# A change to a kernel

A Trainium2 kernel in Tile for eight cores. Each change is traced through the code before it is run; then its result is given, and at the end why.

## The kernel

This version passes the check below. Lines that stand in the diff are not repeated here, as marked.

~~~python
import numpy as np
import ml_dtypes
import concourse.bass as bass
import concourse.tile as tile
from concourse import mybir
from concourse.libnrt import (
    PhysicalAddress,
    get_dma_mask_from_physical,
    logical_to_physical_core_id,
)
F32 = mybir.dt.float32
BF16 = mybir.dt.bfloat16
F16 = mybir.dt.float16
ACT = mybir.ActivationFunctionType
ALU = mybir.AluOpType
AX = mybir.AxisListType
NCORE = 8
NIMG = 8
T = 198
NTOK = NIMG * T
NT = 13
D = 192
HEADS = 12
M16 = 1536.0
def input_shard_spec():
    return {"x": (("core_a", "core_b", "hbm"), None, None, None)}
def _tables():
    ident = np.eye(128, dtype=np.float32)
    inv = 1.0 / 10000.0 ** (np.arange(0, 16, 2, dtype=np.float32) / 16.0)
    fr = np.arange(T, dtype=np.float32)[:, None] * inv[None, :]
    fr = np.repeat(fr, 2, axis=-1)
    blk = np.concatenate([np.cos(fr).T, np.sin(fr).T], 0)
    cs = np.tile(blk, (4, 2)).astype(np.float32)
    dup = np.zeros((128, 128), np.float32)
    for h in range(4):
        for a in range(32):
# ... lines 37 to 201 stand in the diff
                        dst = xT[:, :, t0:t0 + 196].rearrange("p (c i) (y q) -> p c i q y", i=2, y=14)
# ... lines 203 to 221 stand in the diff
            nc.vector.bn_aggr(mv[:r], st[:r])
            u = sp.tile([128, 1], F32, name="u1")
# ... lines 224 to 270 stand in the diff
                        lhsT=ke[g][b:b + 32, h // 4, n * T + hf * 99:n * T + hf * 99 + 99],
                        rhs=qe[g][b:b + 32, h // 4, n * T:(n + 1) * T],
# ... lines 273 to 381 stand in the diff
                    if r == 0:
                        if p == 0:
                            cc.wait_entry_barrier(synchronizes=[])
                        tot = 0
# ... lines 386 to 437 stand in the diff
~~~

## The check

Each version is built for the chip and then run in the instruction-level simulator with its race detector on. The run must end, and the outputs must be finite and agree with the reference within bounds. A version can fail by a data race, a semaphore race, a deadlock, NaN or inf, wrong values, a read of memory that it has not written, or a refusal by the build. The simulator fills memory that was never written with NaN and refuses most reads of bytes that still belong to an earlier tile. Tile gives a tile its slot at its first write; tiles of one tag take their slots in the order in which the code first writes them, while other ready work may be reordered; a deadlock over slots is found when the kernel is built. The race detector takes semaphore waits and drains, with what follows from them, as order. Queue order serves between TensorE's matmuls and transposes, except in the row-tile case below; on another engine it does not order a compute instruction's write after an earlier compute instruction's read, whatever the distance. It also counts as data races, when nothing orders them, two engines on one PSUM bank and 32-partition quadrant, reads included; two matmuls from different row tiles of one tiling mode into one bank and quadrant; and two Pool instructions in which different Q7 cores both read or both write the same 16 partitions, the cores being counted from each operand's start partition. A wait on an engine's compute instruction covers its earlier compute instructions. Most reads of SBUF or PSUM bytes last written under another tensor's name are refused, padding included.

## Change 1, to the kernel above

~~~diff
--- before.py
+++ after.py
@@ -37,165 +37,175 @@
             for b in range(32):
                 if a % 16 == b % 16:
                     dup[h * 32 + a, h * 32 + b] = 1.0
-    sel = np.zeros((128, NTOK), np.float32)
+    sel = np.zeros((3, NTOK), np.float32)
     for i in range(NIMG):
         sel[0, i * T] = 1.0
         sel[1, i * T + 1] = 1.0
         sel[2, i * T + 2:(i + 1) * T] = 1.0
-    bf = np.concatenate([ident, dup, sel], 1).astype(ml_dtypes.bfloat16)
-    return bf, ident.astype(np.float16), cs
+    bf = np.concatenate([ident, dup], 1).astype(ml_dtypes.bfloat16)
+    return bf, sel.astype(ml_dtypes.bfloat16), ident.astype(np.float16), cs
+def rows(t):
+    return min(128, NTOK - t * 128)
 def kernel(tc, ins, outs):
     nc = tc.nc
     ins = {k: v[tuple(slice(None) for _ in v.shape)] for k, v in ins.items()}
     x = ins["x"]
     out = outs[0][:, :, :].flatten_outer_dims()
-    tb, t16, tcs = _tables()
+    tb, tsel, t16, tcs = _tables()
     tb_d = nc.inline_tensor(tb, name="tab_bf")
+    sel_d = nc.inline_tensor(tsel, name="tab_sel")
     t16_d = nc.inline_tensor(t16, name="tab_f16")
     cs_d = nc.inline_tensor(tcs, name="tab_cs")
+    recv = nc.dram_tensor("recv_rows", [(NCORE - 1) * NTOK, D], BF16)
+    PIECES = [(0, 4), (4, 8), (8, 11), (11, 13)]
     with tc.tile_pool(name="const", bufs=1) as cp, \
-            tc.tile_pool(name="ework", bufs=2) as ewp, \
+            tc.tile_pool(name="patch", bufs=1) as xp, \
+            tc.tile_pool(name="work", bufs=2) as wp, \
+            tc.tile_pool(name="ffn", bufs=3) as fp, \
             tc.tile_pool(name="small", bufs=6) as sp, \
-            tc.tile_pool(name="psum", bufs=8, space=bass.MemoryType.PSUM) as pp:
-        patch_pool = tc.tile_pool(name="patch", bufs=1)
-        xp = patch_pool.__enter__()
-        obuf = cp.tile([128, NT, D], BF16, name="obuf")
-        recv = cp.tile([128, NCORE - 1, NT, D], BF16, name="recv")
-        def bank(shape, dt, name):
-            t = pp.tile([128, 2048 // mybir.dt.size(dt)], dt, tag="bank", name=name)
-            return t
-        xg = []
+            tc.tile_pool(name="psum", bufs=1, space=bass.MemoryType.PSUM) as pp:
+        TAGS = {"s": 3, "pv": 1, "ug": 2, "m": 2}
+        def bank(dt, name, tag):
+            return pp.tile([128, 2048 // mybir.dt.size(dt)], dt, tag=tag, bufs=TAGS[tag], name=name)
         PG = [(0, 3), (3, 6), (6, 8)]
-        for g, (ia, ib) in enumerate(PG):
-            P = (ib - ia) * 42
-            xt_ = xp.tile([P, 16 * 224], BF16, name=f"xg{g}")
-            eng = nc.sync if g % 2 == 0 else nc.scalar
-            eng.dma_start(
-                out=xt_[:],
-                in_=x[ia:ib].rearrange("n c (py pi) w -> (n c py) (pi w)", pi=16),
-            )
-            xg.append(xt_)
-        tabs = cp.tile([128, 256 + NTOK], BF16, name="tabs")
-        nc.gpsimd.dma_start(out=tabs[:], in_=tb_d[:, :])
+        xg = [xp.tile([(b - a) * 42, 16 * 224], BF16, name=f"xg{g}") for g, (a, b) in enumerate(PG)]
+        def load_x(g, eng):
+            ia, ib = PG[g]
+            eng.dma_start(out=xg[g][:], in_=x[ia:ib].rearrange("n c (py pi) w -> (n c py) (pi w)", pi=16))
+        tabs = cp.tile([128, 256], BF16, name="tabs")
+        wl = xp.tile([96, 2, 768], BF16, name="wl")
+        wq = xp.tile([96, 6, D], BF16, name="wq")
+        wpj = xp.tile([96, 2, D], BF16, name="wpj")
+        wi = xp.tile([128, 8, D], BF16, name="wi")
+        wo = xp.tile([96, 2, 512], BF16, name="wo")
+        cs = cp.tile([128, 2 * T], F32, name="cs")
+        id16 = cp.tile([128, 128], F16, name="id16")
+        selw = cp.tile([128, D], BF16, name="selw")
+        sel = cp.tile([128, NTOK], BF16, name="sel")
+        wpT = cp.tile([97, 2, D], BF16, name="wpT")
+        gin_b = cp.tile([128, D], BF16, name="gin_b")
+        gout_b = cp.tile([128, 512], BF16, name="gout_b")
+        nc.vector.memset(selw[:], 0.0)
+        nc.vector.memset(sel[:], 0.0)
+        load_x(0, nc.sync)
+        nc.scalar.dma_start(out=tabs[:], in_=tb_d[:, :])
+        nc.scalar.dma_start(out=wl[:], in_=ins["L0_tok_W_lin"].rearrange("(a p) f -> p a f", p=96))
+        nc.sync.dma_start(out=wq[:], in_=ins["L0_attn_w_qkv"].rearrange("(a p) f -> p a f", p=96))
+        nc.gpsimd.dma_start(out=sel[0:3, :], in_=sel_d[:, :])
+        nc.gpsimd.dma_start(out=selw[0:1, :], in_=ins["cls_tok"].flatten_outer_dims())
+        nc.gpsimd.dma_start(out=selw[1:2, :], in_=ins["L0_tok_cls_token"])
+        nc.gpsimd.dma_start(out=selw[2:3, :], in_=ins["L0_tok_b_lin"].unsqueeze(0))
+        nc.scalar.dma_start(out=cs[:], in_=cs_d[:, :])
+        load_x(1, nc.sync)
+        nc.gpsimd.dma_start(out=wpj[:], in_=ins["L0_attn_w_proj"].rearrange("(a p) f -> p a f", p=96))
+        nc.gpsimd.dma_start(out=wpT[96:97, 1, :], in_=ins["L0_attn_b_proj"].unsqueeze(0))
+        nc.gpsimd.dma_start(out=wi[:], in_=ins["L0_ffn_w_in"].rearrange("(a p) f -> p a f", p=128))
+        nc.gpsimd.dma_start(out=wo[:], in_=ins["L0_ffn_w_out"].rearrange("(a p) f -> p a f", p=96))
+        load_x(2, nc.sync)
+        nc.sync.dma_start(out=id16[:], in_=t16_d[:, :])
+        nc.sync.dma_start(out=gin_b[:], in_=ins["L0_ffn_g_in"].unsqueeze(0).broadcast_to((128, D)))
+        nc.sync.dma_start(out=gout_b[:], in_=ins["L0_ffn_g_out"].unsqueeze(0).broadcast_to((128, 512)))
         ident = tabs[:, 0:128]
         dupm = tabs[:, 128:256]
-        sel = tabs[:, 256:256 + NTOK]
-        wl = xp.tile([96, 2, 768], BF16, name="wl")
-        nc.sync.dma_start(out=wl[:], in_=ins["L0_tok_W_lin"].rearrange("(a p) f -> p a f", p=96))
-        wq = xp.tile([96, 6, D], BF16, name="wq")
-        nc.scalar.dma_start(out=wq[:], in_=ins["L0_attn_w_qkv"].rearrange("(a p) f -> p a f", p=96))
-        cs = cp.tile([128, 2 * T], F32, name="cs")
-        nc.gpsimd.dma_start(out=cs[:], in_=cs_d[:, :])
-        id16 = cp.tile([128, 128], F16, name="id16")
-        nc.gpsimd.dma_start(out=id16[:], in_=t16_d[:, :])
-        selw = cp.tile([128, D], BF16, name="selw")
-        nc.vector.memset(selw[:], 0.0)
-        nc.sync.dma_start(out=selw[0:1, :], in_=ins["cls_tok"].flatten_outer_dims())
-        nc.sync.dma_start(out=selw[1:2, :], in_=ins["L0_tok_cls_token"])
-        nc.sync.dma_start(out=selw[2:3, :], in_=ins["L0_tok_b_lin"].unsqueeze(0))
-        wpj = xp.tile([96, 2, D], BF16, name="wpj")
-        nc.scalar.dma_start(out=wpj[:], in_=ins["L0_attn_w_proj"].rearrange("(a p) f -> p a f", p=96))
-        wi = xp.tile([128, 8, D], BF16, name="wi")
-        nc.gpsimd.dma_start(out=wi[:], in_=ins["L0_ffn_w_in"].rearrange("(a p) f -> p a f", p=128))
-        wo = xp.tile([96, 2, 512], BF16, name="wo")
-        nc.gpsimd.dma_start(out=wo[:], in_=ins["L0_ffn_w_out"].rearrange("(a p) f -> p a f", p=96))
-        gin_b = cp.tile([128, D], BF16, name="gin_b")
-        nc.gpsimd.dma_start(out=gin_b[:], in_=ins["L0_ffn_g_in"].unsqueeze(0).broadcast_to((128, D)))
-        gout_b = cp.tile([128, 512], BF16, name="gout_b")
-        nc.gpsimd.dma_start(out=gout_b[:], in_=ins["L0_ffn_g_out"].unsqueeze(0).broadcast_to((128, 512)))
         ex = cp.tile([128, 4], F32, name="ex")
         nc.vector.memset(ex[:, 0:1], 0.5)
         nc.vector.memset(ex[:, 1:2], -0.5)
         nc.vector.memset(ex[:, 2:3], -4.0)
         ones_f = cp.tile([128, 128], F32, name="ones_f")
         nc.vector.memset(ones_f[:], 1.0)
+        obuf = cp.tile([128, NT, D], BF16, name="obuf")
         xT = cp.tile([128, 6, NTOK], BF16, name="xT")
         for i in range(NIMG):
-            nc.gpsimd.memset(xT[:, :, i * T:i * T + 2], 0.0)
+            nc.vector.memset(xT[:, :, i * T:i * T + 2], 0.0)
         zT = cp.tile([96, 2, NTOK], BF16, name="zT")
         h_all = cp.tile([128, NT, D], F32, name="h_all")
         attnT = cp.tile([97, 2, NTOK], BF16, name="attnT")
-        nc.gpsimd.memset(attnT[96:97, 1, :], 1.0)
+        va = [cp.tile([99, 2, HEADS, 17], BF16, name=f"va{s}") for s in range(3)]
         wlT = cp.tile([128, 6, D], BF16, name="wlT")
-        for hf in range(2):
-            ps = bank(None, BF16, "ps_wl")
-            for j in range(3):
-                for a in range(2):
-                    o = (j * 2 + a) * 96
-                    nc.tensor.transpose(ps[:, o:o + 96], wl[:, a, (hf * 3 + j) * 128:(hf * 3 + j + 1) * 128], ident[:96, :96])
-            nc.vector.tensor_copy(wlT[:, hf * 3:hf * 3 + 3, :], ps[:, 0:576].rearrange("p (j f) -> p j f", j=3))
         wqk = cp.tile([96, 2, 768], BF16, name="wqk")
         wv = cp.tile([96, 2, D], BF16, name="wv")
-        for kc in range(2):
-            ps = bank(None, BF16, "ps_wq")
-            for a in range(6):
-                nc.tensor.transpose(ps[:96, a * 96:(a + 1) * 96], wq[:, a, kc * 96:(kc + 1) * 96], ident[:96, :96])
-            src = ps[:96, 0:384].rearrange("p (h d) -> p h d", d=16)
-            srcp = ps[:96, 0:384].rearrange("p (h i two) -> p h i two", i=8, two=2)
-            dst = wqk[:, kc, :].rearrange("p (h e) -> p h e", e=32)
-            dstp = wqk[:, kc, :].rearrange("p (h e i two) -> p h e i two", e=2, i=8, two=2)
-            nc.vector.tensor_copy(dst[:, :, 0:16], src)
-            nc.vector.tensor_scalar(out=dstp[:, :, 1, :, 0], in0=srcp[:, :, :, 1], scalar1=-1.0, scalar2=None, op0=ALU.mult)
-            nc.vector.tensor_copy(dstp[:, :, 1, :, 1], srcp[:, :, :, 0])
-            nc.vector.tensor_copy(wv[:, kc, :], ps[:96, 384:576])
-        wpT = cp.tile([97, 2, D], BF16, name="wpT")
-        nc.sync.dma_start(out=wpT[96:97, 1, :], in_=ins["L0_attn_b_proj"].unsqueeze(0))
-        ps = bank(None, BF16, "ps_wp")
-        for kc in range(2):
-            for a in range(2):
-                o = kc * D + a * 96
-                nc.tensor.transpose(ps[:96, o:o + 96], wpj[:, a, kc * 96:(kc + 1) * 96], ident[:96, :96])
-        nc.vector.tensor_copy(wpT[:96, :, :], ps[:96, 0:2 * D].rearrange("p (k f) -> p k f", k=2))
-        def ternary(w, P, nfree, total, name):
-            red = cp.tile([P, 1], F32, name=name + "red")
-            nc.vector.tensor_reduce(out=red[:], in_=w, axis=AX.XY, op=ALU.add, apply_absolute_value=True)
-            sm = bank(None, F32, name + "sm")
-            nc.tensor.matmul(sm[:, 0:1], lhsT=ones_f[:P, :], rhs=red[:], start=True, stop=True)
-            sd = cp.tile([128, 1], F32, name=name + "sd")
-            nc.vector.tensor_scalar(out=sd[:], in0=sm[:, 0:1], scalar1=1.0 / total, scalar2=1e-5, op0=ALU.mult, op1=ALU.max)
-            sc = cp.tile([128, 1], F32, name=name + "sc")
-            nc.vector.reciprocal(sc[:], sd[:])
-            q = xp.tile([P] + nfree, F32, name=name + "q")
-            nc.gpsimd.tensor_scalar(out=q[:], in0=w, scalar1=sc[:P], scalar2=1.0, op0=ALU.mult, op1=ALU.min)
-            q16 = xp.tile([P] + nfree, F16, name=name + "q16")
-            nc.gpsimd.tensor_scalar(out=q16[:], in0=q[:], scalar1=-1.0, scalar2=M16, op0=ALU.max, op1=ALU.add)
-            return q16, sd
-        qi, sd_i = ternary(wi[:], 128, [8, D], 1024 * D, "wi_")
-        qo, sd_o = ternary(wo[:], 96, [2, 512], 512 * D, "wo_")
         winT = cp.tile([96, 2, 1024], BF16, name="winT")
-        for kc in range(2):
-            ps = bank(None, F16, "ps_wi")
-            for a in range(8):
-                nc.tensor.transpose(ps[:96, a * 128:(a + 1) * 128], qi[:, a, kc * 96:(kc + 1) * 96], id16[:])
-            nc.vector.tensor_scalar(out=winT[:, kc, :], in0=ps[:96, :], scalar1=-M16, scalar2=None, op0=ALU.add)
         woutT = cp.tile([128, 4, D], BF16, name="woutT")
-        ps = bank(None, F16, "ps_wo")
-        for j in range(4):
-            for a in range(2):
-                o = j * D + a * 96
-                nc.tensor.transpose(ps[:, o:o + 96], qo[:, a, j * 128:(j + 1) * 128], id16[:96, :96])
-        nc.vector.tensor_scalar(out=woutT[:], in0=ps[:, 0:768].rearrange("p (j f) -> p j f", j=4), scalar1=-M16, scalar2=None, op0=ALU.add)
-        wsc_i = cp.tile([128, 1], F32, name="wsc_i")
-        nc.vector.tensor_scalar(out=wsc_i[:], in0=sd_i[:], scalar1=1e-5, scalar2=None, op0=ALU.mult)
-        wsc_o = cp.tile([128, 1], F32, name="wsc_o")
-        nc.vector.tensor_scalar(out=wsc_o[:], in0=sd_o[:], scalar1=1e-5, scalar2=None, op0=ALU.mult)
-        def rows(t):
-            return min(128, NTOK - t * 128)
+        wsc = {}
+        def prep_wlin():
+            for hf in range(2):
+                ps = bank(BF16, "ps_wl", "s")
+                for j in range(3):
+                    for a in range(2):
+                        o = (j * 2 + a) * 96
+                        nc.tensor.transpose(ps[:, o:o + 96], wl[:, a, (hf * 3 + j) * 128:(hf * 3 + j + 1) * 128], ident[:96, :96])
+                nc.scalar.copy(wlT[:, hf * 3:hf * 3 + 3, :], ps[:, 0:576].rearrange("p (j f) -> p j f", j=3))
+        def prep_wqkv():
+            for kc in range(2):
+                ps = bank(BF16, "ps_wq", "ug")
+                for a in range(6):
+                    nc.tensor.transpose(ps[:96, a * 96:(a + 1) * 96], wq[:, a, kc * 96:(kc + 1) * 96], ident[:96, :96])
+                src = ps[:96, 0:384].rearrange("p (h d) -> p h d", d=16)
+                srcp = ps[:96, 0:384].rearrange("p (h i two) -> p h i two", i=8, two=2)
+                dst = wqk[:, kc, :].rearrange("p (h e) -> p h e", e=32)
+                dstp = wqk[:, kc, :].rearrange("p (h e i two) -> p h e i two", e=2, i=8, two=2)
+                nc.vector.tensor_copy(dst[:, :, 0:16], src)
+                nc.vector.tensor_scalar(out=dstp[:, :, 1, :, 0], in0=srcp[:, :, :, 1], scalar1=-1.0, scalar2=None, op0=ALU.mult)
+                nc.scalar.copy(dstp[:, :, 1, :, 1], srcp[:, :, :, 0])
+                nc.scalar.copy(wv[:, kc, :], ps[:96, 384:576])
+        def prep_ffn():
+            ps = bank(BF16, "ps_wp", "m")
+            for kc in range(2):
+                for a in range(2):
+                    o = kc * D + a * 96
+                    nc.tensor.transpose(ps[:96, o:o + 96], wpj[:, a, kc * 96:(kc + 1) * 96], ident[:96, :96])
+            nc.scalar.copy(wpT[:96, :, :], ps[:96, 0:2 * D].rearrange("p (k f) -> p k f", k=2))
+            yield
+            q16s = {}
+            for name, w, P, nfree, total in (("i", wi, 128, [8, D], 1024 * D), ("o", wo, 96, [2, 512], 512 * D)):
+                red = cp.tile([P, 1], F32, name="red" + name)
+                junk = xp.tile([P] + nfree, BF16, name="junk" + name)
+                nc.scalar.activation(junk[:], w[:], ACT.Abs, accum_out=red[:])
+                sm = bank(F32, "sm", "m")
+                nc.tensor.matmul(sm[:, 0:1], lhsT=ones_f[:P, :], rhs=red[:], start=True, stop=True)
+                sd = cp.tile([128, 1], F32, name="sd" + name)
+                nc.vector.tensor_scalar(out=sd[:], in0=sm[:, 0:1], scalar1=1.0 / total, scalar2=1e-5, op0=ALU.mult, op1=ALU.max)
+                sc = cp.tile([128, 1], F32, name="sc" + name)
+                nc.vector.reciprocal(sc[:], sd[:])
+                ws = cp.tile([128, 1], F32, name="ws" + name)
+                nc.vector.tensor_scalar(out=ws[:], in0=sd[:], scalar1=1e-5, scalar2=None, op0=ALU.mult)
+                wsc[name] = ws
+                q16 = xp.tile([P] + nfree, F16, name="q16" + name)
+                nc.gpsimd.tensor_scalar(out=q16[:], in0=w[:], scalar1=sc[:P], scalar2=M16, op0=ALU.mult, op1=ALU.add)
+                nc.vector.tensor_scalar(out=q16[:], in0=q16[:], scalar1=M16 - 1.0, scalar2=M16 + 1.0, op0=ALU.max, op1=ALU.min)
+                q16s[name] = q16
+                yield
+            qi, qo = q16s["i"], q16s["o"]
+            for kc in range(2):
+                ps = bank(F16, "ps_wi", "m")
+                for a in range(8):
+                    nc.tensor.transpose(ps[:96, a * 128:(a + 1) * 128], qi[:, a, kc * 96:(kc + 1) * 96], id16[:])
+                nc.vector.tensor_scalar(out=winT[:, kc, :], in0=ps[:96, :], scalar1=-M16, scalar2=None, op0=ALU.add)
+                yield
+            ps = bank(F16, "ps_wo", "m")
+            for j in range(4):
+                for a in range(2):
+                    o = j * D + a * 96
+                    nc.tensor.transpose(ps[:, o:o + 96], qo[:, a, j * 128:(j + 1) * 128], id16[:96, :96])
+            nc.vector.tensor_scalar(out=woutT[:], in0=ps[:, 0:768].rearrange("p (j f) -> p j f", j=4), scalar1=-M16, scalar2=None, op0=ALU.add)
+            yield
         flip = [0]
         def patch_group(g):
             ia, ib = PG[g]
             ni = ib - ia
             P = ni * 42
-            xr = xp.tile([P, 2, 14, 128], BF16, name=f"xr{g}")
             for ih in range(2):
-                nc.vector.tensor_copy(
-                    xr[:, ih].rearrange("p px (pi pj) -> p pi px pj", pj=16),
+                xr = xp.tile([P, 14, 128], BF16, name="xr", tag="xr", bufs=3)
+                eng = nc.gpsimd if (g > 0 and ih == 1) else nc.vector
+                eng.tensor_copy(
+                    xr[:].rearrange("p px (pi pj) -> p pi px pj", pj=16),
                     xg[g][:, ih * 1792:(ih + 1) * 1792].rearrange("p (pi px pj) -> p pi px pj", pi=8, px=14),
                 )
+                yield
                 for ph in range(2):
-                    ps = bank(None, BF16, "ps_x")
+                    ps = bank(BF16, "ps_x", "ug")
                     for k in range(7):
-                        nc.tensor.transpose(ps[:, k * P:(k + 1) * P], xr[:, ih, ph * 7 + k, :], ident[:P, :P])
+                        nc.tensor.transpose(ps[:, k * P:(k + 1) * P], xr[:, ph * 7 + k, :], ident[:P, :P])
                     pv = ps[:, 0:7 * P].rearrange("p (k n c y) -> p k n c y", k=7, n=ni, c=3)
                     for n in range(ni):
                         t0 = (ia + n) * T + 2
@@ -203,19 +213,21 @@
                         d = dst[:, :, ih, ph * 7:ph * 7 + 7, :]
                         s = pv[:, :, n, :, :].rearrange("p k c y -> p c k y")
                         flip[0] ^= 1
-                        if flip[0]:
+                        if flip[0] or g > 0:
+                            nc.scalar.copy(d, s)
+                        else:
                             nc.vector.tensor_copy(d, s)
-                        else:
-                            nc.scalar.copy(d, s)
+                    yield
         def embed_tile(t):
             r = rows(t)
             t0 = t * 128
-            ps = bank(None, F32, "ps_e")
+            ps = bank(F32, "ps_e", "m")
             nc.tensor.matmul(ps[:r, :D], lhsT=sel[:, t0:t0 + r], rhs=selw[:], start=True, stop=False)
             for j in range(6):
                 nc.tensor.matmul(ps[:r, :D], lhsT=xT[:, j, t0:t0 + r], rhs=wlT[:, j, :], start=False, stop=(j == 5))
             h = h_all[:r, t, :]
             nc.scalar.copy(h, ps[:r, :D])
+            yield
             st = sp.tile([128, 6], F32, name="st1")
             nc.vector.bn_stats(st[:r], h)
             mv = sp.tile([128, 2], F32, name="mv1")
@@ -224,47 +236,56 @@
             nc.gpsimd.tensor_scalar(out=u[:r], in0=mv[:r, 1:2], scalar1=1.0, scalar2=1e-5, op0=ALU.mult, op1=ALU.add)
             rs = sp.tile([128, 1], F32, name="rs1")
             nc.gpsimd.tensor_tensor(out=rs[:r], in0=u[:r], in1=ex[:r, 1:2], op=ALU.pow)
-            z = ewp.tile([128, D], BF16, name="z")
+            yield
+            z = fp.tile([128, D], BF16, name="z")
             nc.vector.tensor_scalar(out=z[:r], in0=h, scalar1=mv[:r, 0:1], scalar2=rs[:r], op0=ALU.subtract, op1=ALU.mult)
-            pt = bank(None, BF16, "ps_zt")
+            yield
+            pt = bank(BF16, "ps_zt", "m")
             for kc in range(2):
                 nc.tensor.transpose(pt[:96, kc * 128:kc * 128 + r], z[:r, kc * 96:(kc + 1) * 96], ident[:r, :r])
             nc.vector.tensor_copy(zT[:, :, t0:t0 + r], pt[:96, 0:256].rearrange("p (k q) -> p k q", k=2)[:, :, :r])
-        qe, ke, va = {}, {}, {}
-        for s in range(4):
-            v_ = cp.tile([99, 2, HEADS, 17], BF16, name=f"va{s}")
-            nc.gpsimd.memset(v_[:], 1.0)
-            va[s] = v_
+            yield
+        qe, ke = {}, {}
         def qkv_group(g):
             c0 = g * 2 * T
             N = 2 * T
             q_t = wp.tile([128, 3, N], BF16, name="q_t")
-            k_t = wp.tile([128, 3, N], BF16, name="k_t")
+            k_t = wp.tile([128, 3, N], BF16, name="k_t", bufs=1)
             kd = wp.tile([128, 3, N], BF16, name="kd")
-            for j in range(6):
-                ps = bank(None, F32, "ps_qk")
+            qe[g], ke[g] = q_t, kd
+            for j in (3, 0, 4, 1, 5, 2):
+                ps = bank(F32, "ps_qk", "m")
                 for kc in range(2):
                     nc.tensor.matmul(ps[:, :N], lhsT=wqk[:, kc, j * 128:(j + 1) * 128], rhs=zT[:, kc, c0:c0 + N], start=(kc == 0), stop=(kc == 1))
                 dst = q_t[:, j, :] if j < 3 else k_t[:, j - 3, :]
                 nc.vector.tensor_tensor(out=dst, in0=ps[:, :N], in1=cs[:], op=ALU.mult)
-            for j in range(3):
-                ps = bank(None, F32, "ps_kd")
-                nc.tensor.matmul(ps[:, :N], lhsT=dupm, rhs=k_t[:, j, :], start=True, stop=True)
-                nc.scalar.copy(kd[:, j, :], ps[:, :N])
-            qe[g], ke[g] = q_t, kd
+                yield
+                if j < 3:
+                    ps = bank(F32, "ps_kd", "m")
+                    nc.tensor.matmul(ps[:, :N], lhsT=dupm, rhs=k_t[:, j, :], start=True, stop=True)
+                    nc.scalar.copy(kd[:, j, :], ps[:, :N])
+                    yield
         def attn_image(i):
             g, n = i // 2, i % 2
-            v_ = va[i % 4]
-            ps = bank(None, F32, "ps_v")
+            v_ = va[i % 3]
+            ps = bank(F32, "ps_v", "m")
             for hf in range(2):
                 c0 = i * T + hf * 99
                 for kc in range(2):
                     nc.tensor.matmul(ps[:99, hf * D:(hf + 1) * D], lhsT=zT[:, kc, c0:c0 + 99], rhs=wv[:, kc, :], start=(kc == 0), stop=(kc == 1))
             nc.scalar.copy(v_[:, :, :, 0:16], ps[:99, 0:2 * D].rearrange("p (a h d) -> p a h d", a=2, d=16))
             PT = wp.tile([99, HEADS, 2, T], BF16, name="PT")
+            pv = [None]
+            def pv_head(h):
+                if pv[0] is None:
+                    pv[0] = bank(F32, "ps_pv", "pv")
+                for qt in range(2):
+                    o = qt * 204 + h * 17
+                    for hf in range(2):
+                        nc.tensor.matmul(pv[0][:, o:o + 17], lhsT=PT[:, h, hf, qt * 70:qt * 70 + 128], rhs=v_[:, hf, h, :], start=(hf == 0), stop=(hf == 1))
             for h in range(HEADS):
                 b = 32 * (h % 4)
-                s_ps = bank(None, F32, "ps_s")
+                s_ps = bank(F32, "ps_s", "s")
                 for hf in range(2):
                     nc.tensor.matmul(
                         s_ps[:99, hf * T:(hf + 1) * T],
@@ -273,109 +294,130 @@
                         start=True, stop=True,
                     )
                 nc.scalar.activation(PT[:, h, :, :], s_ps[:99, 0:2 * T].rearrange("p (a q) -> p a q", a=2), ACT.Exp, scale=0.25)
-            pv = bank(None, F32, "ps_pv")
-            for qt in range(2):
-                for h in range(HEADS):
-                    o = qt * 204 + h * 17
-                    for hf in range(2):
-                        nc.tensor.matmul(pv[:, o:o + 17], lhsT=PT[:, h, hf, qt * 70:qt * 70 + 128], rhs=v_[:, hf, h, :], start=(hf == 0), stop=(hf == 1))
-            pvv = pv[:, 0:408].rearrange("p (h e) -> p h e", e=17)
+                if h >= 4:
+                    pv_head(h - 4)
+                yield
+            for h in range(HEADS - 4, HEADS):
+                pv_head(h)
+            yield
+            pvv = pv[0][:, 0:408].rearrange("p (h e) -> p h e", e=17)
             R = wp.tile([128, 24, 1], F32, name="R")
             nc.vector.reciprocal(R[:], pvv[:, :, 16:17])
             at = wp.tile([128, 2, D], BF16, name="at")
             nc.vector.tensor_tensor(out=at[:].rearrange("p a (h d) -> p (a h) d", d=16), in0=pvv[:, :, 0:16], in1=R[:].broadcast_to((128, 24, 16)), op=ALU.mult)
-            pt = bank(None, BF16, "ps_at")
+            yield
+            pt = bank(BF16, "ps_at", "m")
             for kc in range(2):
                 for qt in range(2):
                     o = (kc * 2 + qt) * 128
                     nc.tensor.transpose(pt[:96, o:o + 128], at[:, qt, kc * 96:(kc + 1) * 96], ident[:])
             ptv = pt[:96, 0:512].rearrange("p (k a q) -> p k a q", k=2, a=2)
             nc.vector.tensor_copy(attnT[:96, :, i * T:i * T + 99], ptv[:, :, 0, 0:99])
-            nc.scalar.copy(attnT[:96, :, i * T + 99:(i + 1) * T], ptv[:, :, 1, 29:128])
+            nc.vector.tensor_copy(attnT[:96, :, i * T + 99:(i + 1) * T], ptv[:, :, 1, 29:128])
+            yield
         def ffn_tile(t):
             r = rows(t)
             t0 = t * 128
-            ps = bank(None, F32, "ps_pj")
+            wsc_i, wsc_o = wsc["i"], wsc["o"]
+            ps = bank(F32, "ps_pj", "m")
             nc.tensor.matmul(ps[:r, :D], lhsT=attnT[:96, 0, t0:t0 + r], rhs=wpT[:96, 0, :], start=True, stop=False)
             nc.tensor.matmul(ps[:r, :D], lhsT=attnT[:97, 1, t0:t0 + r], rhs=wpT[:97, 1, :], start=False, stop=True)
-            h1 = wp.tile([128, D], F32, name="h1", bufs=3)
+            h1 = fp.tile([128, D], F32, name="h1")
             nc.vector.tensor_tensor(out=h1[:r], in0=ps[:r, :D], in1=h_all[:r, t, :], op=ALU.add)
+            yield
             st = sp.tile([128, 6], F32, name="st2")
             nc.vector.bn_stats(st[:r], h1[:r])
             mv = sp.tile([128, 2], F32, name="mv2")
             nc.vector.bn_aggr(mv[:r], st[:r])
-            hc = wp.tile([128, D], F32, name="hc")
-            nc.vector.scalar_tensor_tensor(out=hc[:r], in0=h1[:r], scalar=mv[:r, 0:1], in1=gin_b[:r], op0=ALU.subtract, op1=ALU.mult)
-            A = sp.tile([128, 1], F32, name="A1")
-            nc.vector.tensor_reduce(out=A[:r], in_=hc[:r], axis=AX.X, op=ALU.max, apply_absolute_value=True)
             u = sp.tile([128, 1], F32, name="u2")
             nc.gpsimd.tensor_scalar(out=u[:r], in0=mv[:r, 1:2], scalar1=1e-10 * (1 + 1e-6), scalar2=1e-21, op0=ALU.mult, op1=ALU.add)
             tcc = sp.tile([128, 2], F32, name="tcc")
             nc.gpsimd.tensor_tensor(out=tcc[:r], in0=u[:r].broadcast_to((r, 2)), in1=ex[:r, 0:2], op=ALU.pow)
+            hc = fp.tile([128, D], F32, name="hc")
+            nc.vector.scalar_tensor_tensor(out=hc[:r], in0=h1[:r], scalar=mv[:r, 0:1], in1=gin_b[:r], op0=ALU.subtract, op1=ALU.mult)
+            A = sp.tile([128, 1], F32, name="A1")
+            nc.vector.tensor_reduce(out=A[:r], in_=hc[:r], axis=AX.X, op=ALU.max, apply_absolute_value=True)
+            yield
             Bs = sp.tile([128, 1], F32, name="Bs")
             nc.vector.tensor_scalar(out=Bs[:r], in0=A[:r], scalar1=tcc[:r, 0:1], scalar2=1.0 / 127.0, op0=ALU.max, op1=ALU.mult)
             rB = sp.tile([128, 1], F32, name="rB")
             nc.vector.reciprocal(rB[:r], Bs[:r])
+            q1 = fp.tile([128, D], F16, name="q1")
+            nc.vector.tensor_scalar(out=q1[:r], in0=hc[:r], scalar1=rB[:r], scalar2=M16, op0=ALU.mult, op1=ALU.add)
             bet = sp.tile([128, 1], F32, name="bet")
             nc.vector.tensor_scalar(out=bet[:r], in0=Bs[:r], scalar1=tcc[:r, 1:2], scalar2=wsc_i[:r], op0=ALU.mult, op1=ALU.mult)
             hb = sp.tile([128, 1], F32, name="hb")
             nc.vector.tensor_scalar(out=hb[:r], in0=bet[:r], scalar1=0.5, scalar2=None, op0=ALU.mult)
-            q1 = wp.tile([128, D], F16, name="q1")
-            nc.vector.tensor_scalar(out=q1[:r], in0=hc[:r], scalar1=rB[:r], scalar2=M16, op0=ALU.mult, op1=ALU.add)
-            pt = bank(None, F16, "ps_q1")
-            for kc in range(2):
-                nc.tensor.transpose(pt[:96, kc * 128:kc * 128 + r], q1[:r, kc * 96:(kc + 1) * 96], id16[:r, :r])
-            q1T = wp.tile([96, 2, 128], BF16, name="q1T")
-            nc.vector.tensor_scalar(out=q1T[:, :, :r], in0=pt[:96, 0:256].rearrange("p (k q) -> p k q", k=2)[:, :, :r], scalar1=-M16, scalar2=None, op0=ALU.add)
-            up = bank(None, F32, "ps_up")
-            gt = bank(None, F32, "ps_gt")
-            for kc in range(2):
-                nc.tensor.matmul(gt[:r, :], lhsT=q1T[:, kc, :r], rhs=winT[:, kc, 512:1024], start=(kc == 0), stop=(kc == 1))
-            for kc in range(2):
-                nc.tensor.matmul(up[:r, :], lhsT=q1T[:, kc, :r], rhs=winT[:, kc, 0:512], start=(kc == 0), stop=(kc == 1))
-            th = wp.tile([128, 512], F32, name="th")
-            nc.scalar.activation(th[:r], gt[:r, :], ACT.Tanh, scale=hb[:r])
-            y1 = wp.tile([128, 512], F32, name="y1")
-            nc.vector.scalar_tensor_tensor(out=y1[:r], in0=th[:r], scalar=1.0, in1=gt[:r, :], op0=ALU.add, op1=ALU.mult)
-            y2 = wp.tile([128, 512], F32, name="y2")
-            nc.vector.tensor_tensor(out=y2[:r], in0=y1[:r], in1=up[:r, :], op=ALU.mult)
-            sq = wp.tile([128, 512], BF16, name="sq")
-            SS = sp.tile([128, 1], F32, name="SS")
-            nc.scalar.activation(sq[:r], y2[:r], ACT.Square, accum_out=SS[:r])
-            y3 = wp.tile([128, 512], F32, name="y3")
-            nc.gpsimd.tensor_tensor(out=y3[:r], in0=y2[:r], in1=gout_b[:r], op=ALU.mult)
-            A2 = sp.tile([128, 1], F32, name="A2")
-            nc.vector.tensor_reduce(out=A2[:r], in_=y3[:r], axis=AX.X, op=ALU.max, apply_absolute_value=True)
             b4 = sp.tile([128, 1], F32, name="b4")
             nc.gpsimd.tensor_tensor(out=b4[:r], in0=bet[:r], in1=ex[:r, 2:3], op=ALU.pow)
             w2 = sp.tile([128, 1], F32, name="w2")
             nc.gpsimd.tensor_scalar(out=w2[:r], in0=b4[:r], scalar1=4e-16, scalar2=1e30, op0=ALU.mult, op1=ALU.min)
+            yield
+            pt = bank(F16, "ps_q1", "m")
+            for kc in range(2):
+                nc.tensor.transpose(pt[:96, kc * 128:kc * 128 + r], q1[:r, kc * 96:(kc + 1) * 96], id16[:r, :r])
+            q1T = fp.tile([96, 2, 128], BF16, name="q1T")
+            nc.vector.tensor_scalar(out=q1T[:, :, :r], in0=pt[:96, 0:256].rearrange("p (k q) -> p k q", k=2)[:, :, :r], scalar1=-M16, scalar2=None, op0=ALU.add)
+            yield
+            gt = bank(F32, "ps_gt", "ug")
+            up = bank(F32, "ps_up", "ug")
+            for kc in range(2):
+                nc.tensor.matmul(gt[:r, :], lhsT=q1T[:, kc, :r], rhs=winT[:, kc, 512:1024], start=(kc == 0), stop=(kc == 1))
+            for kc in range(2):
+                nc.tensor.matmul(up[:r, :], lhsT=q1T[:, kc, :r], rhs=winT[:, kc, 0:512], start=(kc == 0), stop=(kc == 1))
+            th = fp.tile([128, 512], F32, name="th")
+            nc.scalar.activation(th[:r], gt[:r, :], ACT.Tanh, scale=hb[:r])
+            yield
+            y1 = fp.tile([128, 512], F32, name="y1")
+            nc.vector.scalar_tensor_tensor(out=y1[:r], in0=th[:r], scalar=1.0, in1=gt[:r, :], op0=ALU.add, op1=ALU.mult)
+            y2 = fp.tile([128, 512], F32, name="y2")
+            nc.vector.tensor_tensor(out=y2[:r], in0=y1[:r], in1=up[:r, :], op=ALU.mult)
+            yield
+            sq = fp.tile([128, 512], BF16, name="sq")
+            SS = sp.tile([128, 1], F32, name="SS")
+            nc.scalar.activation(sq[:r], y2[:r], ACT.Square, accum_out=SS[:r])
+            y3 = fp.tile([128, 512], F32, name="y3")
+            nc.gpsimd.tensor_tensor(out=y3[:r], in0=y2[:r], in1=gout_b[:r], op=ALU.mult)
+            yield
             u2 = sp.tile([128, 1], F32, name="u3")
             nc.vector.tensor_scalar(out=u2[:r], in0=SS[:r], scalar1=1e-10 / 512.0, scalar2=w2[:r], op0=ALU.mult, op1=ALU.add)
             tc2 = sp.tile([128, 2], F32, name="tc2")
             nc.gpsimd.tensor_tensor(out=tc2[:r], in0=u2[:r].broadcast_to((r, 2)), in1=ex[:r, 0:2], op=ALU.pow)
+            A2 = sp.tile([128, 1], F32, name="A2")
+            nc.vector.tensor_reduce(out=A2[:r], in_=y3[:r], axis=AX.X, op=ALU.max, apply_absolute_value=True)
+            yield
             Bs2 = sp.tile([128, 1], F32, name="Bs2")
             nc.vector.tensor_scalar(out=Bs2[:r], in0=A2[:r], scalar1=tc2[:r, 0:1], scalar2=1.0 / 127.0, op0=ALU.max, op1=ALU.mult)
             rB2 = sp.tile([128, 1], F32, name="rB2")
             nc.vector.reciprocal(rB2[:r], Bs2[:r])
             gam = sp.tile([128, 1], F32, name="gam")
             nc.vector.tensor_scalar(out=gam[:r], in0=Bs2[:r], scalar1=tc2[:r, 1:2], scalar2=wsc_o[:r], op0=ALU.mult, op1=ALU.mult)
-            q2 = wp.tile([128, 512], F16, name="q2")
+            q2 = fp.tile([128, 512], F16, name="q2")
             nc.gpsimd.tensor_scalar(out=q2[:r], in0=y3[:r], scalar1=rB2[:r], scalar2=M16, op0=ALU.mult, op1=ALU.add)
-            pt2 = bank(None, F16, "ps_q2")
+            yield
+            pt2 = bank(F16, "ps_q2", "m")
             for j in range(4):
                 nc.tensor.transpose(pt2[:, j * 128:j * 128 + r], q2[:r, j * 128:(j + 1) * 128], id16[:r, :r])
-            q2T = wp.tile([128, 4, 128], BF16, name="q2T")
+            q2T = fp.tile([128, 4, 128], BF16, name="q2T")
             nc.scalar.activation(q2T[:, :, :r], pt2[:, 0:512].rearrange("p (j q) -> p j q", j=4)[:, :, :r], ACT.Copy, bias=-M16)
-            po = bank(None, F32, "ps_o")
+            yield
+            po = bank(F32, "ps_o", "m")
             for j in range(4):
                 nc.tensor.matmul(po[:r, :D], lhsT=q2T[:, j, :r], rhs=woutT[:, j, :], start=(j == 0), stop=(j == 3))
             nc.vector.scalar_tensor_tensor(out=obuf[:r, t, :], in0=po[:r, :D], scalar=gam[:r], in1=h1[:r], op0=ALU.mult, op1=ALU.add)
-        pieces = [(0, 4), (4, 8), (8, 11), (11, 13)]
-        nc.gpsimd.memset(recv[:].rearrange("p a t f -> p (a t f)").bitcast(F32), 0.0)
-        with tc.collective(replica_groups=[list(range(8))], shared_outs=[recv[:]], sems=len(pieces)) as cc:
+            yield
+        recv_v = recv[:, :]
+        def rrows(s, a, b):
+            if b == NT:
+                return None
+            return recv_v[s * NTOK + a * 128:s * NTOK + b * 128, :].rearrange("(t p) f -> p t f", p=128)
+        def splits(a, b):
+            if b == NT:
+                return ([(a, 12)] if a < 12 else []) + [(12, 13)]
+            return [(a, b)]
+        with tc.collective(replica_groups=[list(range(8))], shared_outs=[recv_v], sems=len(PIECES)) as cc:
             def send(p):
-                a, b = pieces[p]
+                a, b = PIECES[p]
                 for arm in tc.SwitchCoreId([mybir.EngineType.Pool]):
                     r = arm.logical % 8
                     root = logical_to_physical_core_id(arm.logical - r, arm.node_id_4)
@@ -386,52 +428,111 @@
                         for s in range(1, 8):
                             src = logical_to_physical_core_id(arm.logical + s, arm.node_id_4)
                             tot += get_dma_mask_from_physical(src, root).bit_count()
-                        cc.wait_inc(cc.sems[p], tot, acquire=[recv[:, :, a:b, :]])
+                        tot *= len(splits(a, b))
+                        cc.wait_inc(cc.sems[p], tot, acquire=[recv_v])
                     else:
                         pa = PhysicalAddress.from_phys(root)
-                        cc.remote_dma(
-                            recv[:, r - 1, a:b, :], obuf[:, a:b, :],
-                            remote_sem=cc.sems[p], pid=pa.pnc, routing_id=pa.rid,
-                            dma_engine_mask=get_dma_mask_from_physical(arm.pa.phys, root),
-                        )
-            def store_recv(p):
-                a, b = pieces[p]
-                for s in range(NCORE):
-                    src = obuf if s == 0 else None
-                    row0 = s * NTOK
-                    eng = nc.sync
-                    bf = min(b, 12)
-                    view = obuf[:, a:bf, :] if s == 0 else recv[:, s - 1, a:bf, :]
-                    eng.dma_start(out=out[row0 + a * 128:row0 + bf * 128, :].rearrange("(t p) f -> p t f", p=128), in_=view)
-                    if b == NT:
-                        r = rows(12)
-                        view = obuf[:r, 12, :] if s == 0 else recv[:r, s - 1, 12, :]
-                        eng.dma_start(out=out[row0 + 12 * 128:row0 + 12 * 128 + r, :], in_=view)
-            nc.gpsimd.memset(obuf[:, 12, :], 0.0)
-            emb_done = 0
-            ffn_done = 0
-            sent = 0
-            for g in range(3):
-                patch_group(g)
-                lim = PG[g][1] * T
-                while emb_done < NT and (emb_done * 128 + rows(emb_done)) <= lim:
-                    embed_tile(emb_done)
-                    emb_done += 1
-            patch_pool.__exit__(None, None, None)
-            work_pool = tc.tile_pool(name="work", bufs=2, reuse_waits="tile")
-            wp = work_pool.__enter__()
-            for g in range(4):
-                qkv_group(g)
-                for n in range(2):
-                    i = 2 * g + n
-                    attn_image(i)
-                    lim = (i + 1) * T
-                    while ffn_done < NT and ffn_done * 128 + rows(ffn_done) <= lim:
-                        ffn_tile(ffn_done)
-                        ffn_done += 1
-                        if ffn_done == pieces[sent][1]:
-                            send(sent)
-                            sent += 1
-            for p in range(len(pieces)):
-                store_recv(p)
-            work_pool.__exit__(None, None, None)
+                        base = (r - 1) * NTOK
+                        for (ta, tb_) in splits(a, b):
+                            if ta == 12:
+                                k = rows(12)
+                                dst = recv_v[base + 1536:base + 1536 + k, :]
+                                src_ap = obuf[:k, 12, :]
+                            else:
+                                dst = recv_v[base + ta * 128:base + tb_ * 128, :].rearrange("(t p) f -> p t f", p=128)
+                                src_ap = obuf[:, ta:tb_, :]
+                            cc.remote_dma(
+                                dst, src_ap,
+                                remote_sem=cc.sems[p], pid=pa.pnc, routing_id=pa.rid,
+                                dma_engine_mask=get_dma_mask_from_physical(arm.pa.phys, root),
+                            )
+            def store_piece(p):
+                a, b = PIECES[p]
+                e = min(b * 128, NTOK)
+                nc.sync.dma_start(
+                    out=out[NTOK:, :].rearrange("(s t) f -> s t f", t=NTOK)[:, a * 128:e, :],
+                    in_=recv_v.rearrange("(s t) f -> s t f", t=NTOK)[:, a * 128:e, :],
+                )
+                for (ta, tb_) in splits(a, b):
+                    if ta == 12:
+                        nc.scalar.dma_start(out=out[1536:NTOK, :], in_=obuf[:rows(12), 12, :])
+                    else:
+                        nc.scalar.dma_start(out=out[ta * 128:tb_ * 128, :].rearrange("(t p) f -> p t f", p=128), in_=obuf[:, ta:tb_, :])
+            def run(gen):
+                for _ in gen:
+                    pass
+            prep_wlin()
+            run(patch_group(0))
+            prep_wqkv()
+            def interleave(*gens):
+                gens = list(gens)
+                while gens:
+                    for g_ in list(gens):
+                        try:
+                            next(g_)
+                        except StopIteration:
+                            gens.remove(g_)
+            interleave(*[embed_tile(t) for t in range(4)])
+            nc.gpsimd.memset(attnT[96:97, 1, :], 1.0)
+            for v_ in va:
+                nc.gpsimd.memset(v_[:], 1.0)
+            run(qkv_group(0))
+            qkv_ready = {0}
+            def prep_thread():
+                yield from prep_ffn()
+                yield from patch_group(1)
+                for t in range(4, 9):
+                    yield from embed_tile(t)
+                yield from qkv_group(1)
+                qkv_ready.add(1)
+                yield from patch_group(2)
+                for t in range(9, 13):
+                    yield from embed_tile(t)
+                yield from qkv_group(2)
+                qkv_ready.add(2)
+                yield from qkv_group(3)
+                qkv_ready.add(3)
+            prep = prep_thread()
+            state = {"prep": True, "next": 0, "done": 0, "sent": 0, "lim": 0}
+            active = []
+            MAXACT = 3
+            def step_prep():
+                if state["prep"]:
+                    try:
+                        next(prep)
+                    except StopIteration:
+                        state["prep"] = False
+            def refill():
+                while len(active) < MAXACT and state["next"] < NT and state["next"] * 128 + rows(state["next"]) <= state["lim"]:
+                    active.append(ffn_tile(state["next"]))
+                    state["next"] += 1
+            rr = [0]
+            def step_ffn():
+                refill()
+                if not active:
+                    return
+                rr[0] = (rr[0] + 1) % len(active)
+                g_ = active[rr[0]]
+                try:
+                    next(g_)
+                except StopIteration:
+                    active.remove(g_)
+                    state["done"] += 1
+                    if state["sent"] < len(PIECES) and state["done"] == PIECES[state["sent"]][1]:
+                        send(state["sent"])
+                        if state["sent"] >= 1:
+                            store_piece(state["sent"] - 1)
+                        state["sent"] += 1
+            for i in range(NIMG):
+                while i // 2 not in qkv_ready:
+                    step_prep()
+                    step_ffn()
+                for _ in attn_image(i):
+                    step_prep()
+                    step_ffn()
+                    if len(active) > 1:
+                        step_ffn()
+                state["lim"] = (i + 1) * T
+            while state["done"] < NT:
+                step_ffn()
+            store_piece(len(PIECES) - 1)
~~~

### Trace

1. The diff, hunk by hunk.
   - `sel` shrinks to 3 rows and gets its own DRAM table `tab_sel`; `tabs` becomes [128, 256].
   - `recv` changes from an SBUF tile to `nc.dram_tensor("recv_rows", [(NCORE - 1) * NTOK, D], BF16)`. The pools are `const`, `patch`, `work`, `ffn` (bufs=3), `small` and PSUM with tags s/pv/ug/m.
   - Loads move between queues. `sel` and `selw` are memset and then partly loaded.
   - Weight preparation, patch, embed, qkv, attention and ffn become generators. `va` has 3 tiles and `k_t` has bufs=1. The ternary clamp moves to fp16.
   - The memsets of `recv` and of `obuf[:, 12, :]` are removed.
   - Piece 3 is sent as two remote DMAs and `tot` is scaled. `store_piece` copies DRAM to DRAM.
   - A Python driver interleaves the generators and counts finished ffn tiles.

2. PSUM: `TAGS` gives 3+1+2+2 = 8 banks of 2 KiB, which is the whole of PSUM. SBUF in bytes per partition: const about 69,600, patch about 53,800, work about 32,700, ffn 14,080*3 = 42,240, and 22 small tags times 6 at 32 B, about 4,200. That is near 202,600 against about 212,992, so it fits.

3. Does `sel` hold unwritten rows? `nc.vector.memset(sel[:], 0.0)` covers all 128 rows and the DMA then fills `sel[0:3, :]`. `selw` follows the same pattern. `wpT` row 96 is read only through `wpT[:97, 1, :]`, which the bias DMA writes. `attnT[96:97, 1, :]` is memset before any ffn tile is traced. These close.

4. Does the fp16 clamp change the weights? fp16 has spacing 1 between 1024 and 2048, so `w*sc + 1536` rounds to an integer; the clamp to 1535..1537 then leaves -1, 0 or 1 after the subtraction. Clamping before or after rounding gives the same result here. The `ACT.Abs` accumulator adds fp32 results per partition, and `red` is complete before the matmul.

5. Can `q_t` (2 slots) deadlock? Prep yields: `prep_ffn` 6, `patch_group(1)` 6, five embeds of 4 = 20, `qkv_group(1)` 9, total 41. An image yields 15 times, so images 0 and 1 use 30 steps. The loop before image 2 uses steps 31 to 42, and step 42 adds 1 to `qkv_ready` and makes the first yield of `patch_group(2)`. The remaining 5 + 16 + 9 = 30 steps fill images 2 and 3. Group 2 thus needs group 0's slot after image 1 was traced, and group 3 starts at the step before image 4, after image 3. No write waits on a read traced later.

6. Other slots. Embeds 0..3 are interleaved with `z` at 3 bufs, so z3 waits for z0's transposes. Those need z0 and an "m" bank freed by the ScalarE copy of `ps_e`, and nothing of z3. In "ug", a later `gt` or `ps_x` waits for the earlier tile's y1 and y2, which need only the matmuls and the Tanh already traced. No cycle appears. Each "m" bank is evacuated in the step that fills it.

7. `send` goes by a count of finished tiles. Could a tile finish out of order and leave a piece unwritten? An ffn tile has 11 yields; `obuf` is written on next 11 and the tile counts as done on next 12.
   - Tile 0 ends in image 1. Tiles 1 and 2 run through the loop and image 2, with 2 finishing just before 1. Tile 3 ends in image 3, done = 4, and `send(0)` has tiles 0..3.
   - Tiles 4, 5 and 6 finish by image 5, done = 7. In image 6 tiles 7 and 8 run, 8 stepping first. After 11 iterations both stand at 11; tile 8's next makes done = 8 while tile 7 is not yet counted, but `obuf[:, 7]` is already traced. `send(1)` is complete.
   - Last trip: tiles 10, 11, 12 with order 11, 12, 10. At step 34 tile 11 ends with done = 11, and tile 10 has had 11 nexts, so `send(2)` has 8..10. Tiles 10 and 12 then end, done = 13, and `send(3)` follows.
   The order does slip, but never past an `obuf` write.

8. Semaphore totals. `splits(11, 13)` gives (11,12) and (12,13), hence two remote DMAs per sender and `tot *= 2`. Other pieces have one split. Sender and root use the same mask, each piece has its own semaphore, and the wait takes the full total. Tile 12 is sent as `obuf[:k, 12, :]` with k = 48, so its dropped memset is not missed.

9. Are root's reads ordered after the arrivals? `store_piece(p)` is traced after `send(p+1)`, and `acquire=[recv_v]` ties the read to the Pool waits. Rows `a*128:e` of each source are disjoint from later pieces, for example 0..511 against 512..1023. The last piece is stored after its own wait. On root all 7*1584 rows are written before being read.

10. Who writes `recv_rows` on cores 1 to 7? The removed line `nc.gpsimd.memset(recv[:]..., 0.0)` ran on every core. Now the only writers are `cc.remote_dma(dst, ...)`, aimed at `root`. The `SwitchCoreId` arm covers only the wait or the send. `store_piece` stands outside it and runs on all cores: `in_=recv_v.rearrange("(s t) f -> s t f", t=NTOK)[:, a * 128:e, :]`. On a non-root core no printed line puts bytes there, and no wait brings any. The first `nc.sync.dma_start` of `store_piece(0)` reads 7*512 rows of never-written DRAM and sends them to `out[NTOK:, :]`. Before the change those cores copied zeros. The Trainium skill does not say how internal DRAM starts out; the check says unwritten memory is NaN and that such a read fails.

11. Remaining places. `gin_b` and `gout_b` move from the Pool queue to SP, which cannot cast. Other inputs already load into BF16 over SP, which suggests BF16 inputs, though the dtype of these two is not printed. `ps_wq` is read by VectorE and ScalarE in one bank, which is a tracked same-tensor pair. The `pv` groups finish column by column before the next start, so cleared bits harm no open group.

12. Weighing: slots, counts, semaphores and the arithmetic hold. The one fault is step 10, certain on every schedule for seven cores: a read of unwritten `recv_rows`. The doubt is whether DRAM scratch on cores whose gathered rows nobody compares is policed; the zeros copied there earlier suggest that those rows are not compared. The forecast is a failing read of unwritten memory, with a real chance of a pass.

Verdict before the run: it reads memory that it has not written, or goes out of bounds (chance of passing: 40 in 100).

### Result

The version produced NaN or inf.

~~~text
concourse.bass_interp.WorkerFailure: Worker process crashed during simulation: 2 (exit code 1), 5 (exit code 1), 6 (exit code 1), 7 (exit code 1)
Worker 2 raised bass_rust.NonfiniteError: recv_rows has 688128 nan elements, 100%
(The other workers' errors are in this exception's `raised`, and on stderr.)
~~~

## Trying a fix

Step 10 found this. The message names `recv_rows` on worker 2, and workers 2, 5, 6 and 7 crashed, all non-root; 688128 is 7*512*192, exactly what `store_piece(0)` reads. Every core must again hold zeros in all of `recv_rows` before the collective opens.

~~~diff
--- before.py
+++ after.py
@@ -408,4 +408,10 @@
             yield
         recv_v = recv[:, :]
+        nc.vector.memset(obuf[:], 0.0)
+        for c in range(8):
+            nc.sync.dma_start(
+                out=recv_v[c * 1386:(c + 1) * 1386, :].rearrange("(p t) f -> p t f", p=126),
+                in_=obuf[:126, 0:11, :],
+            )
         def rrows(s, a, b):
             if b == NT:
~~~

Eight DMAs of 126*11 = 1386 rows cover all 11088 rows, so every later piece reads finite bytes too. `obuf` serves as the zero source, so no space is added; its later writes wait for these reads. The risk is whether the collective's entry through `shared_outs=[recv_v]` orders the fill before remote arrivals on root, as it did the former memset. A second fault may also have been hidden. A pass is likelier than not. Chance of passing: 72 in 100.

The patched version passed the check.

The pass confirms that filling `recv_rows` before the collective opens removes the fault, and that the entry orders the fill before root's arrivals in the checker; the patched version was not run on a chip. It cures the fault. "Every core must again hold zeros" is too strong: root's rows are all overwritten before they are read. A store kept to root's arm would also remove the read, but it would leave `out[NTOK:, :]` unwritten on the other cores. The `obuf` writes now wait for eight fill DMAs.

## Why change 1 failed

The check sets the rule: memory never written holds NaN, and a version can fail by reading it, as this one does with its copy out of `recv_rows`. The count is announced only in the r == 0 arm; the join pads the other arms up to it, so a non-root wait passes with no row arrived. Before the change, `nc.gpsimd.memset(recv[:]..., 0.0)` ran on all cores.

On a chip those cores would copy stale bytes into their own `out[NTOK:, :]`, so only the checker objects.

The trace in hindsight. Step 10 decided it. One false phrase stands in step 9, "ties the read to the Pool waits": by default `cc.wait_inc` executes nothing on Pool; the later reads of the buffer in `acquire=` wait for the count themselves. Step 1 says too much of weight preparation: only `prep_ffn` yields, while `prep_wlin` and `prep_wqkv` are plain functions. The orders and counts in steps 5 and 7 hold. The result settles step 12's doubt whether scratch DRAM on cores whose gathered rows may go uncompared is policed: it is. Step 11's dtype of `gin_b` and `gout_b` rested on unprinted lines; the patched version keeps those loads, so the build accepts them.

To carry over. When a gather buffer moves from a memset tile to scratch DRAM that only the root core receives into, check that on every core that runs a read of it, the bytes read are written first, by arrivals that the read waits for or by a fill. A copy left outside the arm also runs on the cores that receive nothing.
